# A change to a kernel

A Trainium2 kernel in raw Bass. Each change is traced through the code before it is run; then its result is given, and at the end why.

## The inputs

From the reference program:

~~~python
kernel_name = 'mk_vit_tower_cls_d1_tok_img768_r4_3d304e'
~~~

The reference program's inputs, by name, type and shape:

~~~text
x: float32 [128, 224, 224, 3]
cls_tok: float32 [1, 1, 192]
L0_tok_W: float32 [3840, 192]
L0_tok_b: float32 [192]
L0_attn_Wq: float32 [192, 192]
L0_attn_Wk: float32 [192, 192]
L0_attn_Wv: float32 [192, 192]
L0_attn_Wo: float32 [192, 192]
L0_attn_anchor_w: float32 [6, 32, 6]
L0_attn_anchors: float32 [6, 6]
L0_attn_lam: float32 [6]
L0_ffn_weight_t: int8 [192, 192]
L0_ffn_bias: float32 [192]
~~~

## The kernel

This version passes the check below. Parts that the changes do not touch are left out, as marked.

~~~python
from contextlib import ExitStack
import concourse.bass as bass
from concourse import mybir
F32 = mybir.dt.float32
F32R = mybir.dt.float32r
BF16 = mybir.dt.bfloat16
I8 = mybir.dt.int8
ALU = mybir.AluOpType
ACT = mybir.ActivationFunctionType
AX_X = mybir.AxisListType.X
B, IMG, CH = 128, 224, 3
PT = 16
G = IMG // PT
HR = PT // 2
D = 192
H, HD = 6, 32
HG = H // 2
NTOK = G * G + 1
TP = NTOK + 1
TC = TP // 2
DC = D // 2
DA = 128
DB = D - DA
BIAS_LO = 96
NF = HR * PT
OW = HG * (HD + 1)
EA = 6
QR = PT // 4
TH = 16
MID, TOP, BOTTOM = range(3)
LN_EPS = 1e-5
SCALE = HD ** -0.5
ACT_INV = 50.0
EFF = 0.02 * 0.01
MAGIC = 12582912.0
GROUPS = 5
INTERIOR, LEFT, RIGHT = range(3)
Q, K, V, O = range(4)
RAW_ORDER = (1, 3, 0, 2, 4)
EARLY = 8
HEAD_AT = (0, 1, 4, 2, 3, 5)
class At:
    def __init__(self, k, r, mod):
        self.k, self.r, self.mod = k, r, mod
    def plus(self, j):
        return At(self.k, self.r + j, self.mod)
    @property
    def fixed(self):
        return isinstance(self.k, int)
    @property
    def n(self):
        return self.k * self.mod + self.r
    @property
    def slot(self):
        return self.r % self.mod
    @property
    def two(self):
        return self.r % 2
    @property
    def pair(self):
        return self.slot // 2
    def pair_count(self, per, more):
        return self.k * (self.mod // 2 * per) + (self.r // 2 * per + more)
    def within(self, count):
        return not self.fixed or 0 <= self.n < count
    def reuses(self, slots):
        return not self.fixed or self.n >= slots
    def count(self, per, more):
        return self.k * (self.mod * per) + (self.r * per + more)
    def landed(self, per):
        return (self.k + (self.r // self.mod + 1)) * per
    def before(self, per):
        return (self.k + self.r // self.mod) * per
def vit_block(nc, x, cls_tok, tok_w, tok_b, wq, wk, wv, wo, anchor_w, anchors, lam, ffn_w, ffn_b, out):
    h_dram = nc.dram_tensor("h_scratch", (B, TP, D), F32).ap()
    xn_dram = nc.dram_tensor("xn_scratch", (B, TP, D), F32).ap()
    x_rows = x.rearrange("(g b) (t q r) w c -> t q b g (r w c)", b=32, q=4, r=QR)
    with ExitStack() as ctx:
        def sb(name, shape, dt=F32, where=ctx):
            return where.enter_context(nc.sbuf_tensor(name, shape, dt))
        def sem(name):
            return ctx.enter_context(nc.semaphore(name))
        banks = [ctx.enter_context(nc.psum_tensor(f"bank{i}", [128, 512], F32)) for i in range(6)]
        o_bank = ctx.enter_context(nc.psum_tensor("o_bank", [128, 2, 512], F32))
        ident = sb("ident", [128, 128])
        wa_hi = sb("wa_hi", [DA, 3, D], F32R)
        wa_lo = sb("wa_lo", [DA, 3, D], F32R)
        wb = sb("wb", [2 * DB, 3, D], F32R)
        wb_rest = sb("wb_rest", [BIAS_LO + 1, 3, D], F32R)
        wo_hi = sb("wo_hi", [DA, 2, D], F32R)
        wo_lo = sb("wo_lo", [DA, 2, D], F32R)
        ffn_w_bf = sb("ffn_w_bf", [DC, 2, D], BF16)
        ffn_bias = sb("ffn_bias", [TC, D])
        minus_half = sb("minus_half", [128, 16])
        h_t = sb("h_t", [B, 2, G + 1, D])
# ... lines 96 to 102 left out
def norm_factors(nc, link, st, v, half):
    link(nc.gpsimd.tensor_tensor(v[0], st[:, :, 1], st[:, :, 4], ALU.add))
    link(nc.gpsimd.tensor_tensor(v[1], st[:, :, 1], st[:, :, 4], ALU.subtract))
    link(nc.gpsimd.tensor_tensor(v[2], st[:, :, 2], st[:, :, 5], ALU.add))
    link(nc.gpsimd.tensor_tensor(v[3], v[1], v[1], ALU.mult))
    link(nc.gpsimd.tensor_scalar(v[4], v[2], 1.0 / D, LN_EPS, ALU.mult, ALU.add))
    link(nc.gpsimd.tensor_scalar(v[5], v[3], 0.25, 0.0, ALU.mult, ALU.add))
    link(nc.gpsimd.tensor_tensor(v[4], v[4], v[5], ALU.add))
    link(nc.gpsimd.tensor_tensor(v[6], v[4], half, ALU.pow))
    link(nc.gpsimd.tensor_scalar(v[7], v[0], -0.5, 0.0, ALU.mult, ALU.add))
def pair_factors(nc, link, st, v, by_tile, half):
    def issue(ins):
        link(ins, False)
    issue(nc.gpsimd.tensor_tensor(by_tile[:, :, 0:2], st[:, :, 1:3], st[:, :, 4:6], ALU.add))
    link(nc.gpsimd.tensor_tensor(v[2], st[:, :, 1], st[:, :, 4], ALU.subtract))
    issue(nc.gpsimd.tensor_tensor(v[3], v[2], v[2], ALU.mult))
    issue(nc.gpsimd.tensor_scalar(v[4], v[1], 4.0 / D, 4.0 * LN_EPS, ALU.mult, ALU.add))
    link(nc.gpsimd.tensor_scalar(v[7], v[0], -0.5, 0.0, ALU.mult, ALU.add))
    link(nc.gpsimd.tensor_tensor(v[5], v[4], v[3], ALU.add))
    link(nc.gpsimd.tensor_tensor(v[6], v[5], half, ALU.pow))
def build_tokens(nc, s):
    (ctx, tokens, sb, sem, banks, ident, wa_hi, wa_lo, wb, wb_rest, wo_hi, wo_lo, ffn_w_bf, ffn_bias, minus_half,
     h_dram, xn_dram, x_rows) = (
        s[n] for n in ("ctx", "tokens", "sb", "sem", "banks", "ident", "wa_hi", "wa_lo", "wb", "wb_rest", "wo_hi",
                       "wo_lo", "ffn_w_bf", "ffn_bias", "minus_half", "h_dram", "xn_dram", "x_rows"))
    h_t, xn_t, stats, ln = (s[n] for n in ("h_t", "xn_t", "stats", "ln"))
    e_t = sb("e_t", [128, 3, 3, 2, 3, D], F32, tokens)
    x_t = sb("x_t", [128, 2, 4, QR * IMG * CH], F32, tokens)
    xt = sb("xt", [128, 2, 2, 3, B], F32, tokens)
    tok_bias = sb("tok_bias", [B, D], F32, tokens)
    w_raw = sb("w_raw", [DA, 3, 2, D], F32, tokens)
    wo_raw = sb("wo_raw", [DA, 2, D], F32, tokens)
    ffn_raw = sb("ffn_raw", [DC, 2, D], I8, tokens)
    an_row = sb("an_row", [DB + 1, H, EA], F32, tokens)
    lam_row = sb("lam_row", [DB + 1, H], F32, tokens)
    kb_row = sb("kb_row", [DB + 1, H, HD], F32, tokens)
    m_right = sb("m_right", [NF, 1], F32, tokens)
    m_left = sb("m_left", [NF, 1], F32, tokens)
    table_in = sb("table_in", [128, 16], F32, tokens)
    assert GROUPS * 6 == 2 * (G + 1)
    raw = h_t[:].rearrange("p a j d -> p (a j d)").rearrange("p (g m s d) -> p g m s d", g=GROUPS, m=2, s=3)
    w_of = [raw[:, RAW_ORDER.index(g)] for g in range(GROUPS)]
    pairs = xn_t[:].rearrange("p j d -> p (j d)")[:, 0:2 * 6 * D].rearrange("p (i m s d) -> p i m s d", i=2, m=2, s=3)
    left_pair, right_pair = pairs[:, 0], pairs[:, 1]
    bias = slice(DB, DB + 1)
    aw_row = xt[bias].rearrange("p a m c b -> p (a m c b)")[:, 0:H * HD * EA].rearrange("p (h d e) -> p h d e", h=H, d=HD)
    upper, lower = slice(0, 64), slice(64, 128)
    x_half = [sem(f"x_half{i}") for i in range(2)]
    x_landed = [sem(f"x_landed{i}") for i in range(2)]
    left_landed = sem("left_landed")
    right_landed = sem("right_landed")
    whole_landed = sem("whole_landed")
    anchors_landed = sem("anchors_landed")
    small_landed = sem("small_landed")
    biases_landed = sem("biases_landed")
    cls_landed = sem("cls_landed")
    pads_stored = sem("pads_stored")
    zeroed = sem("zeroed")
    zeros_made = sem("zeros_made")
    ident_made = sem("ident_made")
    masks_made = sem("masks_made")
    crops_made = sem("crops_made")
    bottom_made = sem("bottom_made")
    crops_copied = sem("crops_copied")
    w_high = sem("w_high")
    bias_step = sem("bias_step")
    table_in_made = sem("table_in_made")
    prep = sem("prep")
    passed = sem("passed")
    turned = sem("turned")
    embedded = sem("embedded")
    h_made = sem("h_made")
    stats_made = sem("stats_made")
    ln_step = sem("ln_step")
    h_stored = [sem(f"h_stored{i}") for i in range(2)]
    xn_stored = sem("xn_stored")
    early_stored = sem("early_stored")
    SMALL = 16 * 5
    ROW = "p g (r w) -> p g r w"
    HALF = IMG * CH // 2
    def crop(row, col, p=slice(0, 128)):
        return e_t[p, row, col]
    K_HEADS = ((0, 2), (2, H))
    def head_first(ap, heads):
        return ap[:, heads[0]:heads[1], :].rearrange("p h d -> p d h")
    def dim_first(ap, heads):
        return ap[:, heads[0] * HD:heads[1] * HD].rearrange("p (d h) -> p d h", d=HD)
    def token_bank(p):
        return banks[4 + p]
    def load_row(eng, t, quarters):
        for q in quarters:
            eng.dma_start(x_t[32 * q:32 * q + 32, t.slot, :, :], x_rows[t.n, q]).then_inc(x_landed[t.slot], 16)
    def load_half_row(eng, half, quarters, landed):
        cols = slice(half * HALF, half * HALF + HALF)
        for q in quarters:
            dst = x_t[32 * q:32 * q + 32, 0, :, :].rearrange(ROW, r=QR)[:, :, :, cols]
            src = x_rows[0, q].rearrange(ROW, r=QR)[:, :, :, cols]
            for g in range(4):
                eng.dma_start(dst[:, g], src[:, g]).then_inc(landed, 16)
    def row_landed(t):
        return t.before(64) if t.slot == 0 else t.landed(64)
    def rows(eng, step):
        for t in range(2):
            step(At(0, t, 2))
        with eng.Fori(1, G // 2 - 1) as k:
            for r in range(2):
                step(At(k, r, 2))
        for t in range(G - 2, G):
            step(At(0, t, 2))
    def row_kind(t):
        return TOP if t.fixed and t.n == 0 else BOTTOM if t.fixed and t.n == G - 1 else MID
    def opens(t, j):
        return t.fixed and t.n == 0 and j == 0
    LN_PER = 10
    with nc.Block() as block:
        @block.sync
        def _(sp):
            def load(dst, src, landed):
                sp.dma_start(dst, src).then_inc(landed, 16)
            for g, landed in ((1, left_landed), (2, left_landed), (3, right_landed), (4, right_landed), (0, whole_landed)):
                load(w_of[g], s["tok_w"][:, RAW_ORDER.index(g)], landed)
            load_half_row(sp, 0, (0, 1), x_half[0])
            load(tok_bias[:], s["tok_b"].rearrange("(o n) -> o n", o=1).broadcast_to([B, D]), biases_landed)
            load_half_row(sp, 1, (0, 1), x_half[1])
            for i, w in enumerate(("wq", "wk", "wv")):
                load(w_raw[:, i, :, :], s[w], small_landed)
            load(wo_raw[:], s["wo"], small_landed)
            load(ffn_raw[:].bitcast(mybir.dt.int32), s["ffn_w"].rearrange("(a p) n -> p a n", p=DC), small_landed)
            load(ffn_bias[:], s["ffn_b"].rearrange("(o n) -> o n", o=1).broadcast_to([TC, D]), biases_landed)
            def step(t):
                if t.fixed and t.n == 0:
                    return
                if t.reuses(2):
                    sp.wait_ge(turned, t.count(G, -G))
                load_row(sp, t, (0, 1))
            rows(sp, step)
            sp.wait_ge(biases_landed, 32)
            at_token = (G - 1) * G + 1
            sp.wait_ge(ln_step, G * LN_PER)
            sp.dma_start(xn_dram[:, at_token:at_token + EARLY, :], xn_t[:, 0:EARLY, :]).then_inc(early_stored, 16)
        @block.tensor
        def _(pe):
            def step(t):
                for j in range(G):
                    p = j % 2
                    pe.wait_ge(turned, t.count(G, j + 1))
                    if not (t.fixed and t.n == 0 and j < 2):
                        pe.wait_ge(h_made, t.count(G, j - 1))
                    if t.fixed and t.n == 0:
                        if j == 0:
                            pe.wait_ge(crops_made, 10)
                            pe.wait_ge(crops_copied, 5)
                        if j == G - 1:
                            pe.wait_ge(crops_made, 12)
                            pe.wait_ge(crops_copied, 7)
                    if t.fixed and t.n == G - 1 and j == 0:
                        pe.wait_ge(bottom_made, 7)
                        pe.wait_ge(crops_copied, 12)
                    col = LEFT if j == 0 else RIGHT if j == G - 1 else INTERIOR
                    for c in range(6):
                        last = pe.matmul(token_bank(p)[:, 0:D], xt[:, p, c // 3, c % 3, :],
                                         e_t[:, row_kind(t), col, c // 3, c % 3, :], start=c == 0, stop=c == 5)
                    last.then_inc(embedded, 1)
            rows(pe, step)
        @block.scalar
        def _(act):
            def high(src, dst, done, **scale):
                nc.scalar.activation(dst, src, ACT.Copy, **scale).then_inc(done, 1)
            def kept(row, p):
                full = crop(row, INTERIOR, p)
                high(full[:, :, 2, :], crop(row, LEFT, p)[:, :, 2, :], crops_copied)
                high(full[:, :, 0, :], crop(row, RIGHT, p)[:, :, 0, :], crops_copied)
            act.dma_start(aw_row, s["anchor_w"].rearrange("h d e -> (h d e)").rearrange("(o n) -> o n", o=1))\
                .then_inc(anchors_landed, 16)
            act.dma_start(an_row[bias], s["anchors"].rearrange("h e -> (h e)").rearrange("(o n) -> o n", o=1))\
                .then_inc(anchors_landed, 16)
            act.dma_start(lam_row[bias], s["lam"].rearrange("(o n) -> o n", o=1)).then_inc(anchors_landed, 16)
            act.wait_ge(ident_made, 2)
            high(minus_half[:], table_in[:], table_in_made)
            act.wait_ge(left_landed, 32)
            load_half_row(act, 0, (2, 3), x_half[0])
            load_half_row(act, 1, (2, 3), x_half[1])
            act.wait_ge(crops_made, 4)
            kept(MID, slice(0, 128))
            act.wait_ge(crops_made, 5)
            act.wait_ge(crops_copied, 2)
            high(crop(MID, LEFT, lower), crop(TOP, LEFT, lower), crops_copied)
            high(crop(MID, INTERIOR, lower), crop(TOP, INTERIOR, lower), crops_copied)
            act.wait_ge(crops_made, 9)
            kept(TOP, upper)
            load_row(act, At(0, 1, 2), (2, 3))
            high(crop(MID, RIGHT, lower), crop(TOP, RIGHT, lower), crops_copied)
            for col in (LEFT, INTERIOR, RIGHT):
                high(crop(MID, col, upper), crop(BOTTOM, col, upper), crops_copied)
            act.wait_ge(small_landed, SMALL)
            high(ffn_raw[:], ffn_w_bf[:], w_high)
            for i in (Q, K, V):
                scale = {"scale": SCALE} if i == K else {}
                for chunk, dst in enumerate((wa_hi, wb)):
                    high(w_raw[:, i, chunk, :], dst[:, i, :], w_high, **scale)
            high(wo_raw[:], wo_hi[:], w_high)
            act.wait_ge(bottom_made, 5)
            kept(BOTTOM, lower)
            def step(t):
                if t.reuses(2):
                    act.wait_ge(turned, t.count(G, -G))
                    load_row(act, t, (2, 3))
            rows(act, step)
        @block.vector
        def _(dve):
            def add(out, a, b):
                nc.vector.tensor_tensor(out, a, b, ALU.add).then_inc(crops_made, 1)
            def masked_add(out, pair, mask, p):
                nc.vector.scalar_tensor_tensor(out=out[:, :, 1, :], in0=pair[:, :, 1, :], scalar=mask[p, 0:1],
                                               in1=out[:, :, 1, :], op0=ALU.mult, op1=ALU.add).then_inc(crops_made, 1)
            def low(dst, src, hi, i):
                if i == K:
                    ins = nc.vector.scalar_tensor_tensor(out=dst, in0=src, scalar=SCALE, in1=hi.bitcast(F32),
                                                         op0=ALU.mult, op1=ALU.subtract)
                else:
                    ins = nc.vector.tensor_tensor(dst, src, hi.bitcast(F32), ALU.subtract)
                ins.then_inc(prep, 1)
            def low_weights(i):
                low(wa_lo[:, i, :], w_raw[:, i, 0, :], wa_hi[:, i, :], i)
                low(wb[DB:2 * DB, i, :], w_raw[DB:2 * DB, i, 1, :], wb[DB:2 * DB, i, :], i)
            def turn(t, j):
                p = j % 2
                if not (t.fixed and t.n == 0 and j < 2):
                    dve.wait_ge(embedded, t.count(G, j - 1))
                pix = x_t[:, t.slot, :, :].rearrange("p g (r c s u) -> p c s g r u", r=QR, s=3, u=TH)[:, j]
                for c in range(3):
                    last = nc.vector.transpose(xt[:, p, :, c, :].rearrange("p m (g b) -> p g m b", b=32), pix[:, c])
                last.then_inc(turned, 1)
            def token(t, j):
                if t.fixed and t.n == 0 and j == 12:
                    dve.wait_ge(bottom_made, 2)
                if t.fixed and t.n == 1 and j == 0:
                    dve.wait_ge(bottom_made, 5)
                    dve.wait_ge(pads_stored, 32)
                if j == 0 and not (t.fixed and t.n < 2):
                    dve.wait_ge(h_stored[t.slot], t.before(16))
                    dve.wait_ge(ln_step, t.count(LN_PER, -LN_PER))
                dve.wait_ge(embedded, t.count(G, j + 1))
                nc.vector.tensor_tensor(h_t[:, t.slot, j, :], token_bank(j % 2)[:, 0:D], tok_bias[:],
                                        ALU.add).then_inc(h_made, 1)
            def measure(t, j):
                dve.wait_ge(h_made, t.count(G, j + 1))
                nc.vector.bn_stats(stats[:, t.slot, j, :], h_t[:, t.slot, j, :]).then_inc(stats_made, 1)
            dve.wait_ge(ident_made, 2)
            diag = ident[:, :].rearrange("p (a b) -> p a b", b=PT)
            for mask, cols in ((m_right, slice(0, HR)), (m_left, slice(HR, PT))):
                nc.vector.tensor_reduce(out=mask[:], in_=diag[:, :, cols], axis=mybir.AxisListType.XY,
                                        op=ALU.add).then_inc(masks_made, 1)
            nc.vector.memset(wb_rest[DB:BIAS_LO, :, :].bitcast(F32), 0.0).then_inc(prep, 1)
            nc.vector.memset(wb_rest[BIAS_LO:BIAS_LO + 1, :, :].bitcast(F32), 0.0).then_inc(prep, 1)
            nc.vector.memset(wo_lo[DB:2 * DB, 1, :].bitcast(F32), 0.0).then_inc(prep, 1)
            dve.wait_ge(anchors_landed, 48)
            nc.vector.tensor_tensor(aw_row, aw_row, an_row[bias].unsqueeze(2).broadcast_to([1, H, HD, EA]), ALU.mult)\
                .then_inc(bias_step, 1)
            dve.wait_ge(bias_step, 1)
            nc.vector.tensor_reduce(out=kb_row[bias], in_=aw_row, axis=AX_X, op=ALU.add).then_inc(bias_step, 1)
            dve.wait_ge(bias_step, 2)
            nc.vector.tensor_tensor(kb_row[bias], kb_row[bias], lam_row[bias].unsqueeze(2).broadcast_to([1, H, HD]),
                                    ALU.mult).then_inc(bias_step, 1)
            dve.wait_ge(bias_step, 3)
            dve.wait_ge(prep, 3)
            for heads in K_HEADS:
                nc.vector.tensor_copy(dim_first(wb_rest[bias, K, :], heads), head_first(kb_row[bias], heads))\
                    .then_inc(bias_step, 1)
            dve.wait_ge(bias_step, 5)
            for heads in K_HEADS:
                nc.vector.tensor_tensor(dim_first(wb_rest[BIAS_LO:BIAS_LO + 1, K, :], heads),
                                        head_first(kb_row[bias], heads),
                                        dim_first(wb_rest[bias, K, :], heads).bitcast(F32),
                                        ALU.subtract).then_inc(bias_step, 1)
            everything = slice(0, 128)
            full, left, right = (crop(MID, col) for col in (INTERIOR, LEFT, RIGHT))
            dve.wait_ge(left_landed, 32)
            add(left_pair, w_of[1], w_of[2])
            dve.wait_ge(right_landed, 32)
            add(right_pair, w_of[3], w_of[4])
            dve.wait_ge(whole_landed, 16)
            dve.wait_ge(crops_made, 2)
            add(left, w_of[0], left_pair)
            dve.wait_ge(crops_made, 3)
            add(full, left, right_pair)
            dve.wait_ge(masks_made, 2)
            dve.wait_ge(crops_made, 4)
            masked_add(left, right_pair, m_left, everything)
            add(right[:, :, 1:3, :], w_of[0][:, :, 1:3, :], right_pair[:, :, 1:3, :])
            dve.wait_ge(crops_made, 6)
            masked_add(right, left_pair, m_right, everything)
            full, left, right = (crop(TOP, col, upper) for col in (INTERIOR, LEFT, RIGHT))
            add(left, w_of[0][upper], w_of[1][upper])
            dve.wait_ge(crops_made, 8)
            add(full, left, w_of[3][upper])
            dve.wait_ge(crops_made, 9)
            masked_add(left, w_of[3][upper], m_left, upper)
            def step(t):
                for j in range(G):
                    if opens(t, j):
                        dve.wait_ge(x_half[0], 256)
                        turn(t, 0)
                        add(right[:, :, 1:3, :], w_of[0][upper, :, 1:3, :], w_of[3][upper, :, 1:3, :])
                        turn(t, 1)
                        dve.wait_ge(crops_made, 11)
                        masked_add(right, w_of[1][upper], m_right, upper)
                        continue
                    if j + 1 < G:
                        if t.fixed and t.n == 0 and j + 1 == G // 2:
                            dve.wait_ge(x_half[1], 256)
                        turn(t, j + 1)
                    elif not (t.fixed and t.n == G - 1):
                        dve.wait_ge(x_landed[t.plus(1).slot], row_landed(t.plus(1)))
                        turn(t.plus(1), 0)
                    if t.fixed and t.n == 0:
                        if j == 1:
                            dve.wait_ge(crops_made, 12)
                            dve.wait_ge(biases_landed, 32)
                        if j == G - 1:
                            dve.wait_ge(cls_landed, 16)
                            nc.vector.bn_stats(stats[:, 0, G, :], h_t[:, 0, G, :])
                    if j > 0:
                        token(t, j - 1)
                        measure(t, j - 1)
                    else:
                        token(t.plus(-1), G - 1)
                        measure(t.plus(-1), G - 1)
                    if t.fixed and t.n == 1:
                        if j == 2:
                            dve.wait_ge(w_high, 8)
                            low_weights(Q)
                        if j == 5:
                            low_weights(K)
                        if j == 8:
                            low_weights(V)
                        if j == 10:
                            low(wo_lo[:, 0, :], wo_raw[:, 0, :], wo_hi[:, 0, :], O)
                            low(wo_lo[0:DB, 1, :], wo_raw[0:DB, 1, :], wo_hi[0:DB, 1, :], O)
                        if j == 12:
                            nc.vector.tensor_copy(wb_rest[0:DB, :, :], wb[0:DB, :, :].bitcast(F32)).then_inc(prep, 1)
                if t.fixed and t.n == G - 1:
                    token(t, G - 1)
                    measure(t, G - 1)
            rows(dve, step)
        @block.gpsimd
        def _(pool):
            pool.memset(ident[:], 0.0).then_inc(zeroed, 1)
            pool.wait_ge(zeroed, 1)
            pool.affine_select(out=ident[:], in_=ident[:], compare_op=ALU.not_equal, fill=1.0, base=0,
# ... lines 453 to 462 left out
            nc.gpsimd.tensor_tensor(right[:, :, 1:3, :], w0[:, :, 1:3, :], w4[:, :, 1:3, :], ALU.add).then_inc(bottom_made, 1)
            for i, (pair, mask) in enumerate(((w4, m_left), (w2, m_right))):
                nc.gpsimd.tensor_scalar(pairs[lower, i, :, 1, :], pair[:, :, 1, :], mask[lower, 0:1], None,
                                        ALU.mult).then_inc(bottom_made, 1)
            pool.wait_ge(bottom_made, 4)
            nc.gpsimd.tensor_tensor(full, left, w4, ALU.add).then_inc(bottom_made, 1)
            pool.wait_ge(bottom_made, 5)
            for i, side in enumerate((left, right)):
                nc.gpsimd.tensor_tensor(side[:, :, 1, :], side[:, :, 1, :], pairs[lower, i, :, 1, :], ALU.add)\
                    .then_inc(bottom_made, 1)
            pool.wait_ge(bottom_made, 7)
            pool.memset(h_t[:, 1, G, :], 0.0).then_inc(zeros_made, 1)
            pool.dma_start(h_t[:, 0, G, :], s["cls_tok"][0, 0:1, :].broadcast_to([B, D])).then_inc(cls_landed, 16)
            pool.wait_ge(zeros_made, 1)
            pool.dma_start(h_dram[:, NTOK, :], h_t[:, 1, G, :]).then_inc(pads_stored, 16)
            pool.dma_start(xn_dram[:, NTOK, :], h_t[:, 1, G, :]).then_inc(pads_stored, 16)
            def step(t):
                first = t.fixed and t.n == 0
                last = t.fixed and t.n == G - 1
                T = G + 1 if first else EARLY if last else G
                p = t.slot
                pool.wait_ge(stats_made, t.count(G, EARLY if last else G))
                at_token = t.n * G + 1
                if not last:
                    pool.dma_start(h_dram[:, bass.ds(at_token, G), :], h_t[:, p, 0:G, :]).then_inc(h_stored[p], 16)
                st = stats[:, p, 0:T, :]
                v = [ln[:, p, i, 0:T] for i in range(8)]
                at = [0]
                def link(ins):
                    at[0] += 1
                    ins.then_inc(ln_step, 1)
                    pool.wait_ge(ln_step, t.count(LN_PER, at[0]))
                    pool.sem_inc(passed, 1)
                norm_factors(nc, link, st, v, minus_half[:, 0:T])
                if not first:
                    pool.wait_ge(xn_stored, t.count(16, 16))
                    pool.sem_inc(passed, 1)
                for j in range(T):
                    norm = nc.gpsimd.tensor_scalar(xn_t[:, j, :], h_t[:, p, j, :], ln[:, p, 7, j:j + 1],
                                                   ln[:, p, 6, j:j + 1], ALU.add, ALU.mult)
                norm.then_inc(ln_step, 1)
                pool.wait_ge(ln_step, t.count(LN_PER, LN_PER))
                pool.sem_inc(passed, 1)
                if first:
                    pool.dma_start(h_dram[:, 0, :], h_t[:, 0, G, :]).then_inc(cls_landed, 16)
                    pool.dma_start(xn_dram[:, 0, :], xn_t[:, G, :]).then_inc(xn_stored, 16)
                if not last:
                    pool.dma_start(xn_dram[:, bass.ds(at_token, G), :], xn_t[:, 0:G, :]).then_inc(xn_stored, 16)
            rows(pool, step)
    return pads_stored, cls_landed, h_stored, xn_stored, early_stored
def build_attention(nc, s):
    (ctx, attention, sb, sem, banks, ident, wa_hi, wa_lo, wb, wb_rest, wo_hi, wo_lo, ffn_w_bf, ffn_bias, minus_half,
     h_dram, xn_dram, out) = (
        s[n] for n in ("ctx", "attention", "sb", "sem", "banks", "ident", "wa_hi", "wa_lo", "wb", "wb_rest", "wo_hi",
                       "wo_lo", "ffn_w_bf", "ffn_bias", "minus_half", "h_dram", "xn_dram", "out"))
    h_t, xn_t, stats, ln, o_bank = (s[n] for n in ("h_t", "xn_t", "stats", "ln", "o_bank"))
    pads_stored, cls_landed, h_stored, xn_stored, early_stored = s["tokens_stored"]
    NS, NP, NX = 2, 3, 3
    MOD = 2 * NP
    BLOCK = 4 * HD
    ST = 3 * HD
    TILE = 4 * HD
    SPLIT = H - 4
    NO_SCORE = -1e30
    def tile(name, shape, dt=F32):
        return sb(name, shape, dt, attention)
    xn_in = tile("xn_in", [TC, NX, 2, DA + 2 * DB])
    x_hi = tile("x_hi", [DA, NP, 2, 2, TP], F32R)
# ... lines 531 to 534 left out
    k_st = tile("k_st", [ST + 3, NP, H, 2, TP], F32R)
    vals = tile("vals", [TC, NS, 2, H, HD])
    pick = tile("pick", [TC, HG, HD])
    neg_max = tile("neg_max", [TC, NS, 2, H])
    max_parts = tile("max_parts", [TC, NS, 2, 2 * H], F32R)
# ... lines 540 to 553 left out
    qx = tile("qx", [TC, NS, 2, D])
    qx_t = tile("qx_t", [DC, NS, 2, TP], BF16)
    y = tile("y", [TC, NS, 2, D])
    S_BANK, T_BANK, MISC = banks[0:2], banks[2], banks[3:6]
    def wide(bank, parts):
        return bank[0:parts, 0:2 * TP].rearrange("p (a n) -> p a n", a=2)
    def rows(bank):
        return bank[0:TC, 0:2 * D].rearrange("p (a n) -> p a n", a=2)
# ... lines 562 to 585 left out
    LAST = (G - 1) % 2
# ... lines 587 to 596 left out
    def pair_of(i):
        return i.plus(3 if i.r % 2 else 2)
    with nc.Block() as block:
        @block.sync
        def _(sp):
            def stack(p, dst, row, heads, src):
                sp.dma_start(dst[row * HD:(row + 1) * HD, p.pair, heads[0]:heads[1], :, :].bitcast(F32),
                             src.bitcast(F32)).then_inc(stacked[p.pair], 16)
            def load_xn(n):
# ... lines 606 to 610 left out
            def step(i):
                f, p, a, c, k, ahead = i.plus(5), pair_of(i), i.plus(1), i.plus(-1), i.plus(-4), i.plus(7)
                if i.fixed and i.n == -5:
                    load_xn(f)
                    load_xn(f.plus(1))
                if ahead.within(B):
                    load_xn(ahead)
                if p.within(B) and i.r % 2:
                    q_first, q_last, k_first = (0, 4), (4, H), (0, SPLIT)
                    q_rows, k_rows = slice(0, SPLIT * HD), slice(SPLIT * HD, BLOCK)
                    sp.wait_ge(qkhi_done, p.pair_count(3, 1))
                    stack(p, q_st, 0, q_first, qk_hi[:, 0, :])
                    stack(p, q_st, 1, q_first, qk_hi[:, 0, :])
                    sp.wait_ge(qklo_done, p.pair_count(3, 1))
                    stack(p, q_st, 2, q_first, qk_lo[:, 0, :])
                    sp.wait_ge(qkhi_done, p.pair_count(3, 2))
                    stack(p, q_st, 0, q_last, qk_hi[q_rows, 1, :])
                    stack(p, q_st, 1, q_last, qk_hi[q_rows, 1, :])
                    stack(p, k_st, 0, k_first, qk_hi[k_rows, 1, :])
                    stack(p, k_st, 2, k_first, qk_hi[k_rows, 1, :])
                    sp.wait_ge(qklo_done, p.pair_count(3, 2))
                    stack(p, q_st, 2, q_last, qk_lo[q_rows, 1, :])
                    stack(p, k_st, 1, k_first, qk_lo[k_rows, 1, :])
                elif p.within(B):
                    k_last = (SPLIT, H)
                    sp.wait_ge(qkhi_done, p.pair_count(3, 3))
                    stack(p, k_st, 0, k_last, qk_hi[:, 2, :])
                    stack(p, k_st, 2, k_last, qk_hi[:, 2, :])
                    sp.wait_ge(qklo_done, p.pair_count(3, 3))
                    stack(p, k_st, 1, k_last, qk_lo[:, 2, :])
                if k.within(B):
                    sp.wait_ge(y_done, k.count(1, 1))
                    sp.dma_start(out[k.n, 0:TC, :], y[:, k.two, 0, :]).then_inc(y_stored[k.slot], 16)
                    sp.dma_start(out[k.n, TC:NTOK, :], y[0:NTOK - TC, k.two, 1, :]).then_inc(y_stored[k.slot], 16)
                if c.within(B):
                    if c.reuses(NS):
                        sp.wait_ge(h1_done, c.count(1, 1 - NS))
                    sp.dma_start(h_in[:, c.two, :, :], h_dram[c.n].rearrange("(c p) d -> p c d", p=TC))\
                        .then_inc(h_landed[c.slot], 16)
                if a.within(B):
                    if a.fixed and a.n == 0:
                        sp.wait_ge(no_score_made, 1)
                    sp.wait_ge(mrow_done, a.count(1, 1))
                    sp.dma_start(q_st[ST:ST + 2, a.pair, :, a.two, :].bitcast(F32), max_rows[:, a.two, :].bitcast(F32))\
                        .then_inc(max_landed[a.slot], 16)
# ... lines 656 to 669 left out
        def _(pe):
            def turn(bank, src, at, widths):
                for ic, width in enumerate(widths):
                    for c in range(2):
                        last = pe.transpose(bank[0:width, ic * TP + c * TC:ic * TP + (c + 1) * TC],
                                            src[:, at, c, ic * widths[0]:ic * widths[0] + width], ident[0:TC, 0:TC])
                return last
            def products(n, w, out_cols, tokens):
                xa_hi, xa_lo = x_hi[:, n.pair, n.two, 0, tokens], x_lo[:, n.pair, n.two, 0, tokens]
                return ((wa_hi[:, w, out_cols], xa_hi), (wa_lo[:, w, out_cols], xa_hi),
                        (wa_hi[:, w, out_cols], xa_lo), (wb[:, w, out_cols], x_hi[:, n.pair, n.two, 1, tokens]),
                        (wb_rest[:, w, out_cols], x_lo[0:BIAS_LO + 1, n.pair, n.two, 1, tokens]))
            def project_block(bank, p, block):
                cols = slice(block * BLOCK, (block + 1) * BLOCK)
                xa_hi, xa_lo = x_hi[:, p.pair, :, 0, :], x_lo[:, p.pair, :, 0, :]
                pairs = ((wa_hi, xa_hi), (wa_lo, xa_hi), (wa_hi, xa_lo), (wb, x_hi[:, p.pair, :, 1, :]),
                         (wb_rest, x_lo[0:BIAS_LO + 1, p.pair, :, 1, :]))
                for i, (weights, inputs) in enumerate(pairs):
# ... lines 688 to 730 left out
                def add_values(at, col, kc):
                    h = HEAD_AT[at]
                    kk = TC if kc == 0 else NTOK - TC
                    pe.matmul(o_bank[at % 4 * HD:(at % 4 + 1) * HD, 0, col:col + TP], vals[0:kk, n.two, kc, h, :],
                              probs[0:kk, n.two, h, kc, :], start=kc == 0, stop=kc == 1)
# ... lines 736 to 761 left out
            def step(i):
# ... lines 763 to 832 left out
                if has_f:
                    pe.wait_ge(xn_landed[f.slot], f.landed(32))
                    if has_p:
                        pe.wait_ge(qkhi_done, p.pair_count(3, 1 if odd else 3))
                        pe.wait_ge(qklo_done, p.pair_count(3, 1 if odd else 3))
                    elif f.plus(-1).within(B):
                        pe.wait_ge(xhi_done, f.count(1, 0))
# ... lines 840 to 845 left out
                if has_g:
# ... lines 847 to 849 left out
                    elif has_k:
                        pe.wait_ge(qxt_done, k.count(1, 1))
                    turn(MISC[0], qx, g.two, (DC, DC)).then_inc(qt_done, 1)
                if has_c:
                    pe.wait_ge(norm_done, c.count(1, 1))
# ... lines 855 to 878 left out
        def _(act):
            def copy(dst, src, done, **affine):
                nc.scalar.activation(dst, src, ACT.Copy, **affine).then_inc(done, 1)
            def exps(n, h):
                act.wait_ge(st_done, n.count(H, h + 1))
                if h == 0 and n.reuses(NS):
                    act.wait_ge(av_done, n.count(1, 1 - NS))
                nc.scalar.activation(probs[:, n.two, h, :, :], wide(T_BANK, TC), ACT.Exp).then_inc(exp_done, 1)
            def high(p, block, bank):
                act.wait_ge(qk_done, p.pair_count(3, block + 1))
                if block == 0 and p.reuses(2):
                    before = p.plus(-2)
                    act.wait_ge(stacked[before.pair], before.landed(192))
                nc.scalar.activation(qk_hi[:, block, :], bank[:, 0:2 * TP], ACT.Copy).then_inc(qkhi_done, 1)
            def step(i):
                f, a, b, c, e, g, k = (i.plus(j) for j in (5, 1, 0, -1, -2, -3, -4))
                has_f, has_a, has_b, has_c, has_e, has_g, has_k = (n.within(B) for n in (f, a, b, c, e, g, k))
                p, odd = pair_of(i), i.r % 2 == 1
                has_p = p.within(B)
                if has_p and odd:
                    high(p, 0, MISC[2])
                if has_c and (odd or not has_p):
                    exps(c, 5)
                if has_p and odd:
                    high(p, 1, MISC[0])
                elif has_p:
                    high(p, 2, MISC[2])
                    if has_c:
                        exps(c, 5)
                if has_c:
                    act.wait_ge(av_done, c.count(1, 1))
                    if c.reuses(NS):
                        act.wait_ge(back_done, c.count(1, 1 - NS))
                    copy(o_t[:, c.two, :, :], wide(o_bank[:, 0, :], TILE), ot_done)
                if has_b:
                    exps(b, 0)
                    exps(b, 1)
                if has_f:
                    act.wait_ge(xt_done, f.count(1, 1))
                    if f.reuses(MOD):
                        act.wait_ge(vp_done, f.count(1, 1 - MOD))
                    copy(x_hi[:, f.pair, f.two, :, :], wide(MISC[2], DA), xhi_done)
                if has_b:
                    exps(b, 2)
                    exps(b, 3)
                if has_c:
                    act.wait_ge(at_done, c.count(1, 1))
                    if c.reuses(NS):
                        act.wait_ge(op_done, c.count(1, 1 - NS))
                    copy(a_mix[:, c.two, :, :], wide(o_bank[:, 0, :], DA), ahi_done)
                if has_b:
                    exps(b, 4)
                if has_a:
                    act.wait_ge(mt_done, a.count(1, 1))
                    if a.reuses(NS):
                        before = a.plus(-NS)
                        act.wait_ge(max_landed[before.slot], before.landed(16))
                    copy(max_rows[:, a.two, :], o_bank[0:2 * H, 1, 0:TP], mrow_done)
                if has_g:
                    act.wait_ge(qt_done, g.count(1, 1))
                    if g.reuses(NS):
                        act.wait_ge(ff_done, g.count(1, 1 - NS))
                    copy(qx_t[:, g.two, :, :], wide(MISC[0], DC), qxt_done, bias=-MAGIC)
                if has_a:
                    act.wait_ge(vp_done, a.count(1, 1))
                    if a.reuses(NS):
                        act.wait_ge(av_done, a.count(1, 1 - NS))
                    copy(vals[:, a.two, :, :, :],
                         MISC[1][0:TC, 0:2 * D].rearrange("p (c h d) -> p c h d", c=2, h=H), v_done)
# ... lines 948 to 952 left out
        def _(dve):
            def maxima(n, h):
# ... lines 955 to 957 left out
                nc.vector.tensor_reduce(out=neg_max[:, n.two, :, h], in_=wide(S_BANK[h % 2], TC)[:, :, 0:NTOK],
                                        axis=AX_X, op=ALU.max, negate=True).then_inc(max_done, 1)
            def add_keys(n):
                dve.wait_ge(exp_done, n.count(H, H))
# ... lines 962 to 965 left out
            def low(p, block, bank):
                dve.wait_ge(qkhi_done, p.pair_count(3, block + 1))
                if block == 0 and p.reuses(2):
                    before = p.plus(-2)
                    dve.wait_ge(stacked[before.pair], before.landed(192))
                nc.vector.tensor_tensor(qk_lo[:, block, :], bank[:, 0:2 * TP], qk_hi[:, block, :].bitcast(F32),
                                        ALU.subtract).then_inc(qklo_done, 1)
            def step(i):
                f, a, b, c, e, g, k = (i.plus(j) for j in (5, 1, 0, -1, -2, -3, -4))
# ... lines 975 to 1017 left out
                if has_c:
# ... lines 1019 to 1026 left out
                    nc.vector.tensor_tensor(att[:, c.two, :, :].rearrange("p c (h d) -> p c h d", h=H),
                                            heads[:, :, 0:H, :], inv.unsqueeze(3).broadcast_to([TC, 2, H, HD]),
                                            ALU.mult).then_inc(norm_done, 1)
                if has_a:
                    maxima(a, 4)
# ... lines 1032 to 1040 left out
                if has_a:
# ... lines 1042 to 1047 left out
                    nc.vector.tensor_tensor(max_parts[:, a.two, :, H:2 * H], neg_max[:, a.two, :, :],
                                            max_parts[:, a.two, :, 0:H].bitcast(F32),
                                            ALU.subtract).then_inc(mpart_done, 1)
                if has_e:
                    dve.wait_ge(h1_done, e.count(1, 1))
# ... lines 1053 to 1055 left out
                if has_c:
# ... lines 1057 to 1062 left out
                    nc.vector.tensor_tensor(a_mix[DB:DA, c.two, 1, :], turned[0:DB, 1, :],
                                            a_mix[0:DB, c.two, 1, :].bitcast(F32), ALU.subtract).then_inc(alo_done, 1)
            nc.vector.memset(pick[:], 0.0).then_inc(consts, 1)
            dve.wait_ge(consts, 1)
# ... lines 1067 to 1069 left out
            for j in range(EARLY, G):
                nc.vector.tensor_scalar(xn_t[:, j, :], h_t[:, LAST, j, :], ln[:, LAST, 7, j:j + 1],
                                        ln[:, LAST, 6, j:j + 1], ALU.add, ALU.mult).then_inc(last_row_xn, 1)
            for im in range(2):
                nc.vector.memset(x_lo[DB:BIAS_LO + 1, :, im, 1, :].bitcast(F32), 1.0).then_inc(consts, 1)
            images(dve, step)
        @block.gpsimd
        def _(pool):
            def step(i):
                a, b, e = i.plus(1), i, i.plus(-2)
                def add_keys(first):
                    pool.wait_ge(exp_done, b.count(H, first + 2))
                    if first and a.within(B):
                        pool.wait_ge(mpart_done, a.count(2, 2))
                    if first == 0 and b.reuses(NS):
                        pool.wait_ge(av_done, b.count(1, 1 - NS))
                    heads = slice(first, first + 2)
                    nc.gpsimd.tensor_tensor(key_sum[:, b.two, heads, :], probs[:, b.two, heads, 0, :],
                                            probs[:, b.two, heads, 1, :], ALU.add).then_inc(pool_sums, 1)
                if b.within(B):
                    add_keys(0)
                if not e.within(B):
                    if b.within(B):
                        add_keys(2)
                    return
                pool.wait_ge(h1_done, e.count(1, 1))
                if e.reuses(NS):
                    pool.wait_ge(y_done, e.count(1, 1 - NS))
                nc.gpsimd.tensor_tensor(hb[:, e.two, :, :], h1[:, e.two, :, :],
                                        ffn_bias[:].unsqueeze(1).broadcast_to([TC, 2, D]), ALU.add).then_inc(hb_done, 1)
                if b.within(B):
                    add_keys(2)
                pool.wait_ge(st2_done, e.count(1, 1))
                st = st2[:, e.two, :, :]
                v = [ln2[:, e.two, j, :] for j in range(9)]
                at = [0]
                def link(ins, needed=True):
                    at[0] += 1
                    ins.then_inc(ln2_step, 1)
                    if needed:
                        pool.wait_ge(ln2_step, e.count(LN2_PER, at[0]))
                        pool.sem_inc(passed, 1)
                pair_factors(nc, link, st, v, ln2[:, e.two, :, :].rearrange("p j c -> p c j"), minus_half[0:TC, 0:2])
                if e.reuses(NS):
                    pool.wait_ge(qt_done, e.count(1, 1 - NS))
                    pool.sem_inc(passed, 1)
                for cc in range(2):
                    nc.gpsimd.tensor_scalar(qx[:, e.two, cc, :], h1[:, e.two, cc, :], v[7][:, cc:cc + 1],
                                            v[6][:, cc:cc + 1], ALU.add, ALU.mult).then_inc(ln2_step, 1)
            pool.memset(key_rows[ST:ST + 3, :], 1.0).then_inc(rows_made, 1)
            pool.wait_ge(rows_made, 1)
            pool.affine_select(out=key_rows[ST:ST + 3, 0:NTOK], in_=key_rows[ST:ST + 3, 0:NTOK], compare_op=ALU.is_ge,
                               fill=0.0, base=1, pattern=[[0, NTOK]], channel_multiplier=-1).then_inc(rows_made, 1)
            pool.wait_ge(rows_made, 2)
            made = [0]
            def link_last(ins):
                made[0] += 1
                ins.then_inc(last_row_ln, 1)
                pool.wait_ge(last_row_ln, made[0])
            norm_factors(nc, link_last, stats[:, LAST, EARLY:G, :], [ln[:, LAST, i, EARLY:G] for i in range(8)],
                         minus_half[:, 0:G - EARLY])
            pool.wait_ge(last_row_xn, G - EARLY)
            pool.memset(q_st[ST:ST + 3, :, :, :, :].bitcast(F32), NO_SCORE).then_inc(no_score_made, 1)
            images(pool, step)
_INS = ["x", "cls_tok", "L0_tok_W", "L0_tok_b", "L0_attn_Wq", "L0_attn_Wk", "L0_attn_Wv", "L0_attn_Wo",
        "L0_attn_anchor_w", "L0_attn_anchors", "L0_attn_lam", "L0_ffn_weight_t", "L0_ffn_bias"]
_OUTS = [((B, NTOK, D), "float32")]
def kernel(**inputs):
# ... lines 1138 to 1143 left out
    for name in _INS:
# ... lines 1145 to 1162 left out
        args.append(nc.dram_tensor(f"in_{name}_dram", a.shape, _mybir.dt.from_np(a.dtype), kind="ExternalInput").ap())
    for i, (shape, dtype) in enumerate(_OUTS):
        dt = _mybir.dt.from_np(_np.dtype(dtype))
        args.append(nc.dram_tensor(f"out_{i}_dram", shape, dt, kind="ExternalOutput").ap())
# ... lines 1167 to 1170 left out
~~~

## The check

Each version is built for the chip and then run in the instruction-level simulator with its race detector on. The run must end, and the outputs must be finite and agree with the reference within bounds. A version can fail by a data race, a semaphore race, a deadlock, NaN or inf, wrong values, a read of memory that it has not written, or a refusal by the build. The simulator fills memory that was never written with NaN and refuses most reads of bytes that still belong to an earlier tile.

## Change 1, to the kernel above

~~~diff
--- before.py
+++ after.py
@@ -145,7 +145,7 @@
     pairs = xn_t[:].rearrange("p j d -> p (j d)")[:, 0:2 * 6 * D].rearrange("p (i m s d) -> p i m s d", i=2, m=2, s=3)
     left_pair, right_pair = pairs[:, 0], pairs[:, 1]
     bias = slice(DB, DB + 1)
-    aw_row = xt[bias].rearrange("p a m c b -> p (a m c b)")[:, 0:H * HD * EA].rearrange("p (h d e) -> p h d e", h=H, d=HD)
+    aw_row = w_raw[bias].rearrange("p i m d -> p (i m d)")[:, 0:H * HD * EA].rearrange("p (h d e) -> p h d e", h=H, d=HD)
     upper, lower = slice(0, 64), slice(64, 128)
     x_half = [sem(f"x_half{i}") for i in range(2)]
     x_landed = [sem(f"x_landed{i}") for i in range(2)]
@@ -154,7 +154,8 @@
     whole_landed = sem("whole_landed")
     anchors_landed = sem("anchors_landed")
     small_landed = sem("small_landed")
-    biases_landed = sem("biases_landed")
+    tok_bias_landed = sem("tok_bias_landed")
+    ffn_bias_landed = sem("ffn_bias_landed")
     cls_landed = sem("cls_landed")
     pads_stored = sem("pads_stored")
     zeroed = sem("zeroed")
@@ -222,21 +223,23 @@
             for g, landed in ((1, left_landed), (2, left_landed), (3, right_landed), (4, right_landed), (0, whole_landed)):
                 load(w_of[g], s["tok_w"][:, RAW_ORDER.index(g)], landed)
             load_half_row(sp, 0, (0, 1), x_half[0])
-            load(tok_bias[:], s["tok_b"].rearrange("(o n) -> o n", o=1).broadcast_to([B, D]), biases_landed)
+            load(tok_bias[:], s["tok_b"].rearrange("(o n) -> o n", o=1).broadcast_to([B, D]), tok_bias_landed)
             load_half_row(sp, 1, (0, 1), x_half[1])
-            for i, w in enumerate(("wq", "wk", "wv")):
-                load(w_raw[:, i, :, :], s[w], small_landed)
-            load(wo_raw[:], s["wo"], small_landed)
-            load(ffn_raw[:].bitcast(mybir.dt.int32), s["ffn_w"].rearrange("(a p) n -> p a n", p=DC), small_landed)
-            load(ffn_bias[:], s["ffn_b"].rearrange("(o n) -> o n", o=1).broadcast_to([TC, D]), biases_landed)
             def step(t):
                 if t.fixed and t.n == 0:
                     return
                 if t.reuses(2):
                     sp.wait_ge(turned, t.count(G, -G))
                 load_row(sp, t, (0, 1))
+                if t.fixed and t.n == 1:
+                    sp.wait_ge(bias_step, 2)
+                for i, w in enumerate(("wq", "wk", "wv")):
+                    load(w_raw[:, i, :, :], s[w], small_landed)
+                load(wo_raw[:], s["wo"], small_landed)
+                load(ffn_raw[:].bitcast(mybir.dt.int32), s["ffn_w"].rearrange("(a p) n -> p a n", p=DC), small_landed)
+                load(ffn_bias[:], s["ffn_b"].rearrange("(o n) -> o n", o=1).broadcast_to([TC, D]), ffn_bias_landed)
             rows(sp, step)
-            sp.wait_ge(biases_landed, 32)
+            sp.wait_ge(ffn_bias_landed, 16)
             at_token = (G - 1) * G + 1
             sp.wait_ge(ln_step, G * LN_PER)
             sp.dma_start(xn_dram[:, at_token:at_token + EARLY, :], xn_t[:, 0:EARLY, :]).then_inc(early_stored, 16)
@@ -294,19 +297,20 @@
             high(crop(MID, RIGHT, lower), crop(TOP, RIGHT, lower), crops_copied)
             for col in (LEFT, INTERIOR, RIGHT):
                 high(crop(MID, col, upper), crop(BOTTOM, col, upper), crops_copied)
-            act.wait_ge(small_landed, SMALL)
-            high(ffn_raw[:], ffn_w_bf[:], w_high)
-            for i in (Q, K, V):
-                scale = {"scale": SCALE} if i == K else {}
-                for chunk, dst in enumerate((wa_hi, wb)):
-                    high(w_raw[:, i, chunk, :], dst[:, i, :], w_high, **scale)
-            high(wo_raw[:], wo_hi[:], w_high)
             act.wait_ge(bottom_made, 5)
             kept(BOTTOM, lower)
             def step(t):
                 if t.reuses(2):
                     act.wait_ge(turned, t.count(G, -G))
                     load_row(act, t, (2, 3))
+                if t.fixed and t.n == G - 2:
+                    act.wait_ge(small_landed, SMALL)
+                    high(ffn_raw[:], ffn_w_bf[:], w_high)
+                    for i in (Q, K, V):
+                        scale = {"scale": SCALE} if i == K else {}
+                        for chunk, dst in enumerate((wa_hi, wb)):
+                            high(w_raw[:, i, chunk, :], dst[:, i, :], w_high, **scale)
+                    high(wo_raw[:], wo_hi[:], w_high)
             rows(act, step)
         @block.vector
         def _(dve):
@@ -325,6 +329,26 @@
             def low_weights(i):
                 low(wa_lo[:, i, :], w_raw[:, i, 0, :], wa_hi[:, i, :], i)
                 low(wb[DB:2 * DB, i, :], w_raw[DB:2 * DB, i, 1, :], wb[DB:2 * DB, i, :], i)
+            def bias_rows():
+                dve.wait_ge(anchors_landed, 48)
+                nc.vector.tensor_tensor(aw_row, aw_row, an_row[bias].unsqueeze(2).broadcast_to([1, H, HD, EA]), ALU.mult)\
+                    .then_inc(bias_step, 1)
+                dve.wait_ge(bias_step, 1)
+                nc.vector.tensor_reduce(out=kb_row[bias], in_=aw_row, axis=AX_X, op=ALU.add).then_inc(bias_step, 1)
+                dve.wait_ge(bias_step, 2)
+                nc.vector.tensor_tensor(kb_row[bias], kb_row[bias], lam_row[bias].unsqueeze(2).broadcast_to([1, H, HD]),
+                                        ALU.mult).then_inc(bias_step, 1)
+                dve.wait_ge(bias_step, 3)
+                dve.wait_ge(prep, 3)
+                for heads in K_HEADS:
+                    nc.vector.tensor_copy(dim_first(wb_rest[bias, K, :], heads), head_first(kb_row[bias], heads))\
+                        .then_inc(bias_step, 1)
+                dve.wait_ge(bias_step, 5)
+                for heads in K_HEADS:
+                    nc.vector.tensor_tensor(dim_first(wb_rest[BIAS_LO:BIAS_LO + 1, K, :], heads),
+                                            head_first(kb_row[bias], heads),
+                                            dim_first(wb_rest[bias, K, :], heads).bitcast(F32),
+                                            ALU.subtract).then_inc(bias_step, 1)
             def turn(t, j):
                 p = j % 2
                 if not (t.fixed and t.n == 0 and j < 2):
@@ -356,25 +380,6 @@
             nc.vector.memset(wb_rest[DB:BIAS_LO, :, :].bitcast(F32), 0.0).then_inc(prep, 1)
             nc.vector.memset(wb_rest[BIAS_LO:BIAS_LO + 1, :, :].bitcast(F32), 0.0).then_inc(prep, 1)
             nc.vector.memset(wo_lo[DB:2 * DB, 1, :].bitcast(F32), 0.0).then_inc(prep, 1)
-            dve.wait_ge(anchors_landed, 48)
-            nc.vector.tensor_tensor(aw_row, aw_row, an_row[bias].unsqueeze(2).broadcast_to([1, H, HD, EA]), ALU.mult)\
-                .then_inc(bias_step, 1)
-            dve.wait_ge(bias_step, 1)
-            nc.vector.tensor_reduce(out=kb_row[bias], in_=aw_row, axis=AX_X, op=ALU.add).then_inc(bias_step, 1)
-            dve.wait_ge(bias_step, 2)
-            nc.vector.tensor_tensor(kb_row[bias], kb_row[bias], lam_row[bias].unsqueeze(2).broadcast_to([1, H, HD]),
-                                    ALU.mult).then_inc(bias_step, 1)
-            dve.wait_ge(bias_step, 3)
-            dve.wait_ge(prep, 3)
-            for heads in K_HEADS:
-                nc.vector.tensor_copy(dim_first(wb_rest[bias, K, :], heads), head_first(kb_row[bias], heads))\
-                    .then_inc(bias_step, 1)
-            dve.wait_ge(bias_step, 5)
-            for heads in K_HEADS:
-                nc.vector.tensor_tensor(dim_first(wb_rest[BIAS_LO:BIAS_LO + 1, K, :], heads),
-                                        head_first(kb_row[bias], heads),
-                                        dim_first(wb_rest[bias, K, :], heads).bitcast(F32),
-                                        ALU.subtract).then_inc(bias_step, 1)
             everything = slice(0, 128)
             full, left, right = (crop(MID, col) for col in (INTERIOR, LEFT, RIGHT))
             dve.wait_ge(left_landed, 32)
@@ -410,6 +415,7 @@
                         continue
                     if j + 1 < G:
                         if t.fixed and t.n == 0 and j + 1 == G // 2:
+                            bias_rows()
                             dve.wait_ge(x_half[1], 256)
                         turn(t, j + 1)
                     elif not (t.fixed and t.n == G - 1):
@@ -418,7 +424,7 @@
                     if t.fixed and t.n == 0:
                         if j == 1:
                             dve.wait_ge(crops_made, 12)
-                            dve.wait_ge(biases_landed, 32)
+                            dve.wait_ge(tok_bias_landed, 16)
                         if j == G - 1:
                             dve.wait_ge(cls_landed, 16)
                             nc.vector.bn_stats(stats[:, 0, G, :], h_t[:, 0, G, :])
@@ -428,7 +434,7 @@
                     else:
                         token(t.plus(-1), G - 1)
                         measure(t.plus(-1), G - 1)
-                    if t.fixed and t.n == 1:
+                    if t.fixed and t.n == G - 2:
                         if j == 2:
                             dve.wait_ge(w_high, 8)
                             low_weights(Q)
~~~

### Trace

1. The hunks, in order.
- `aw_row` moves from `xt[bias]` to `w_raw[bias]`, partition 64, 1152 fp32.
- `biases_landed` becomes `tok_bias_landed` and `ffn_bias_landed`.
- On sync, the loads of `w_raw`, `wo_raw`, `ffn_raw` and `ffn_bias` leave the preamble for `step(t)`, behind a new `bias_step` wait at row 1. The final wait becomes `ffn_bias_landed, 16`.
- On scalar, the `small_landed` wait and the eight `high` copies move into `step`, at row G - 2 = 12.
- On vector, the bias arithmetic becomes `bias_rows()`, called in row 0 at `j + 1 == 7`. The `tok_bias` wait changes to 16.
- On vector, the low parts move from row 1 to row 12.

2. `aw_row`. `w_raw` is `[DA, 3, 2, D]`, so a partition holds 3*2*192 = 1152 elements. The slice takes H*HD*EA = 6*32*6 = 1152, an exact fit. The writer is the scalar-queue DMA of `anchor_w` on `anchors_landed`; the reader waits `anchors_landed, 48` inside `bias_rows()`. `an_row`, `kb_row` and `lam_row` also sit on partition 64, so the two-input operations start in one quadrant. The operands are legal, and the bytes are written before they are read.

3. Can the first weight load overwrite `aw_row` too early? The last read of `aw_row` is the `tensor_reduce`, whose increment brings `bias_step` to 2. At row 1 sync runs `sp.wait_ge(bias_step, 2)` before `load(w_raw[:, i, :, :], ...)`. That line orders the first load. Only vector increments `bias_step`, and each increment follows a wait for the previous ones up to 3, so reaching 2 means the product and the reduction are complete.

4. Does that wait cause a deadlock? Sync has already issued row 1's `load_row` when it blocks. Vector reaches `bias_rows()` at row 0, j = 6, needing `anchors_landed` 48 (scalar queue, issued at the start), `prep` 3 (its own memsets), the pixels of `x_half[0]`, sync's preamble loads of `tok_w` and `tok_b`, Pool's `ident_made`, and PE's `embedded`, which in turn needs vector's crops and scalar's `crops_copied`. The half rows are issued by sync's preamble and by scalar after `left_landed`. None of these depends on sync's row 1, so no cycle forms here.

5. How many times do the moved loads run? The text is `if t.fixed and t.n == 1:` with only `sp.wait_ge(bias_step, 2)` as its body. `for i, w in enumerate(("wq", "wk", "wv")):` stands at the indentation of the `if`, as do the `wo_raw`, `ffn_raw` and `ffn_bias` loads. The early return removes only row 0. `rows` calls `step` for 0 and 1, then `Fori(1, 6)` with k = 1..5 and r = 0, 1 (n = 2..11), then 12 and 13. The loads are therefore issued for n = 1..13: 13 times, not once.

6. Row 1 by hand: five DMAs add 16 each to `small_landed` (SMALL = 80), and one adds 16 to `ffn_bias_landed`. First loop trip, k = 1, r = 0, n = 2: sync waits `turned >= 2*14 - 14 = 14`, runs `load_row`, then issues the same five destinations again. `turned` reaches 14 from vector's transposes of row 0. Does that imply the row-1 weight DMAs have landed? The transposes depend on `x_half` and on PE's `embedded`, none of which waits for `small_landed` or `ffn_bias_landed`. Before row 12 no engine waits on either semaphore.

7. Could the shared sync queue order the two writes of `w_raw[:, 0, :, :]`? The Trainium skill's DMA page says two DMAs through the same engine and queue are not ordered in their writes, and only the full completion semaphore gives an order. No completion wait stands between them. The write of row 1 and the write of row 2 cover the same SBUF bytes with nothing between them: a data race, for `w_raw`, `wo_raw`, `ffn_raw` and `ffn_bias` alike. Equal payloads do not supply an order.

8. A middle trip, n = 6 (k = 3, r = 0): the wait is `turned >= 70`, and the loads go out again over the same bytes. The same gap repeats.

9. The end, n = 12 and 13. Scalar at row 12 runs `act.wait_ge(small_landed, SMALL)` with 80, a value that increments of any of up to 12 or 13 batches can make. By then hundreds may be counted, so it says nothing of the batch in flight. Scalar then reads `w_raw`, `wo_raw` and `ffn_raw`, while sync's row-12 load, released at `turned >= 154`, may still write them. Sync's row-13 load needs only `turned >= 168`, which vector meets before row 12's later columns. Vector's `low_weights` then reads `w_raw` from j = 2 of row 12. Nothing orders the row-13 rewrite with those reads: a second, separate data race.

10. Semaphores. `small_landed` climbs to 13*80 = 1040 and `ffn_bias_landed` to 208, against waits of 80 and 16. Different increments can meet the wait on `ffn_bias_landed`, a semaphore race too, but that wait comes after the last row, well after the doubled writes of row 2.

11. Remaining places. `tok_bias_landed` has one load and a wait of 16. Vector's `w_high` wait of 8 matches 1 + 6 + 1 copies. For a fixed row 12, `At(0, 12, 2).n` is 12, so the scalar and vector guards fire once. Scalar's copies need no vector result of row 12 past j = 2, so no cycle arises. `prep >= 3` in `bias_rows()` precedes every later `prep` increment. The `wb_rest` writes at partitions 64 and 96 follow the three memsets through `prep`. These close.

12. Weighing. The loads outside the `if` give overlapping unordered DMA writes from row 2, present on every schedule, followed by unordered rewrites against scalar and vector reads, followed by the ambiguous count on `ffn_bias_landed`. Values would usually agree because the same data is rewritten, so a value failure is not the first sign. The forecast is a data race on the weight buffers, with a semaphore race as the runner-up.

Verdict before the run: it fails with a data race (chance of passing: 4 in 100).

### Result

The version failed with a data race.

~~~text
RaceCondition: Single-core race (core 0)
WRITE(w_raw) without proper synchronization with prior op WRITE(w_raw) that updates small_landed to 16, but this WRITE only waited on small_landed >= 0. Both are SDMA packets (numbered per (queue, engine) ring, over the whole run, in the order their producers registered them): prior is packets on HWDGE queue of SP (qSPDynamicHW) engines 0,1,2,3,4,5,6,7,8,9,10,11,12,13,14,15 (#24 on engine 0); current is packets on HWDGE queue of SP (qSPDynamicHW) engines 0,1,2,3,4,5,6,7,8,9,10,11,12,13,14,15 (#32 on engine 0): same ring (engine 0), but no packet from #24 up to (not including) #32 carries DMB o [cut]
Prior Instruction I-77 :  SP DMACopy wait:S[bias_step]>=2 out=[dt.float32@w_raw_set:[[1152, 128], [1, 384]]] in=[dt.float32@in_L0_attn_Wq_dram_set:[[384, 128], [1, 384]]] queue=qSPDynamicHW mode=Copy oob_is_err=True cce_op=AluOpType.bypass single_packet=False ant_dge_precooked=True  update:S[small_landed]+=16
Current Instruction I-105 :  SP DMACopy out=[dt.float32@w_raw_set:[[1152, 128], [1, 384]]] in=[dt.float32@in_L0_attn_Wq_dram_set:[[384, 128], [1, 384]]] queue=qSPDynamicHW mode=Copy oob_is_err=True cce_op=AluOpType.bypass single_packet=False ant_dge_precooked=True  update:S[small_landed]+=16
~~~

## Trying a fix

Steps 5 to 7 already found it. I-77, waiting on `bias_step` >= 2, is row 1's `wq` load; I-105 is row 2's repeat, which waited on `small_landed` >= 0. Packets #24 and #32 write `w_raw` unordered; the message is cut after that.

~~~diff
--- before.py
+++ after.py
@@ -234,9 +234,9 @@
                 if t.fixed and t.n == 1:
                     sp.wait_ge(bias_step, 2)
-                for i, w in enumerate(("wq", "wk", "wv")):
-                    load(w_raw[:, i, :, :], s[w], small_landed)
-                load(wo_raw[:], s["wo"], small_landed)
-                load(ffn_raw[:].bitcast(mybir.dt.int32), s["ffn_w"].rearrange("(a p) n -> p a n", p=DC), small_landed)
-                load(ffn_bias[:], s["ffn_b"].rearrange("(o n) -> o n", o=1).broadcast_to([TC, D]), ffn_bias_landed)
+                    for i, w in enumerate(("wq", "wk", "wv")):
+                        load(w_raw[:, i, :, :], s[w], small_landed)
+                    load(wo_raw[:], s["wo"], small_landed)
+                    load(ffn_raw[:].bitcast(mybir.dt.int32), s["ffn_w"].rearrange("(a p) n -> p a n", p=DC), small_landed)
+                    load(ffn_bias[:], s["ffn_b"].rearrange("(o n) -> o n", o=1).broadcast_to([TC, D]), ffn_bias_landed)
             rows(sp, step)
             sp.wait_ge(ffn_bias_landed, 16)
~~~

With the loads inside the row 1 guard, each destination is written once after `bias_step` reaches 2. `small_landed` ends at exactly 80 and `ffn_bias_landed` at 16, so both waits mean full landing before the scalar and vector reads. Row 12 copies give `w_high` 8 without needing later vector work, so no cycle appears. The remaining risk is a hidden fault in left-out lines, or one in the moved bias work; it looks small. Chance of passing: 92 in 100.

The patched version passed the check.

The run confirms that indenting the four load statements under the row 1 guard removes the reported race and that nothing hidden behind it fails the check; the patched version was not run on a chip. The patch cures the fault and adds no order: repeated loads are gone, not merely accepted. It gives up no part of the change, and the printed code shows no other place to mend. One phrase before the run was loose: the wait on `ffn_bias_landed` stands before no scalar or vector read. Sync makes it at the end of the block, and the printed reader of `ffn_bias` is Pool in the attention block.

## Why change 1 failed

The deciding rule is in the Trainium skill's DMA page: one ring does not order two DMAs' writes, and only the completion semaphore does. Before the change the loads stood in sync's preamble and were issued once, so no rewrite needed an order.

Chip harm is unclear: every rewrite carries identical bytes, so values likely hold, but the wait of 16 on `ffn_bias_landed` could in principle be met by increments of mixed batches.

The trace in hindsight. The forecast was right. Step 5 decided it by reading the indentation, and steps 6 and 7 named the pair that the message shows. One count in step 6 is off: the trip for n = 2 issues six destinations again, not five, since the `ffn_bias` load repeats with the five loads on `small_landed`. The result settles that equal payloads and a shared queue do not satisfy the checker. The second faults, row-13 rewrites against the scalar and vector reads (step 9) and the ambiguous count on `ffn_bias_landed` (step 10), were not reported, so they stand on the code alone; the patched version has neither, since each load is issued once. Steps 5 and 7 rest on printed lines. The claims that only vector increments `bias_step` (step 3) and that no engine waits on the load semaphores before row 12 (step 6) also cover the Pool lines 453 to 462, which are left out and which the change does not touch.

To carry over. When one-time DMA loads move from a preamble into a per-row `step`, check by indentation that the loads themselves, and not just their wait, sit under the row guard. Then count issues against the semaphore's constant, since the writes of repeated loads of one buffer are unordered, on one queue or on several, unless something that proves the earlier load complete, such as a wait for its full count, stands between them.
